# A change to a kernel

A Trainium2 kernel in raw Bass. Each change is traced through the code before it is run; then its result is given, and at the end why.

## The reference

~~~python
import numpy as np
import jax
import jax.numpy as jnp
def _softmax(x, axis=-1):
    return jax.nn.softmax(x, axis=axis)
def _gelu(x):
    return jax.nn.gelu(x, approximate=True)
def _silu(x):
    return jax.nn.silu(x)
def _sigmoid(x):
    return jax.nn.sigmoid(x)
def _layernorm(x, axis=-1, eps=1e-05):
    m = jnp.mean(x, axis=axis, keepdims=True)
    v = jnp.var(x, axis=axis, keepdims=True)
    return (x - m) / jnp.sqrt(v + eps)
def _scatter_add(tgt, idx, src, axis=0):
    return tgt.at[idx].add(src)
def _segment_sum(src, seg, n):
    return jax.ops.segment_sum(src, seg, n)
kernel_name = 'mk_gnn_resnorm_d1_gnn_r32_89f8e5'
def setup_inputs(seed: int=0):
    np.random.seed(seed)
    _w = jnp.asarray
    def _rec_inputs():
        import jax
        import jax.numpy as jnp
        _gk = jax.random.key(seed)
        x = -0.0002117 + 1 * jax.random.normal(jax.random.fold_in(_gk, 1), (10000, 512), jnp.float32)
        src = jax.random.randint(jax.random.fold_in(_gk, 2), (10000,), 0, 10000, jnp.int32)
        dst = jnp.minimum((10000 * jax.random.uniform(jax.random.fold_in(_gk, 3), (10000,)) ** 2.0).astype(jnp.int32), 9999)
        _o = jnp.argsort(dst, stable=True)
        src = src[_o]
        dst = dst[_o]
        return (x, src, dst)
    x, src, dst = _rec_inputs()
    def _L0_gnn_setup():
        import jax, jax.numpy as jnp
        import numpy as np
        from functools import partial
        N_NODES = 50000
        N_EDGES = 5000
        D = 512
        N_LAYERS = 8
        LN_EPS = 1e-05
        def _layer_norm(x, g, b):
            mu = jnp.mean(x, axis=-1, keepdims=True)
            var = jnp.mean(jnp.square(x - mu), axis=-1, keepdims=True)
            return (x - mu) * jax.lax.rsqrt(var + LN_EPS) * g + b
        key = jax.random.key(seed)
        ks = jax.random.split(key, 4)
        features = jax.random.normal(ks[0], (N_NODES, D), dtype=jnp.float32)
        src = jax.random.randint(ks[1], (N_EDGES,), 0, N_NODES, dtype=jnp.int64)
        dst = jax.random.randint(ks[2], (N_EDGES,), 0, N_NODES, dtype=jnp.int64)
        Ws = jax.random.normal(ks[3], (N_LAYERS, D, D), dtype=jnp.float32) * (1.0 / np.sqrt(D))
        bs = jnp.zeros((N_LAYERS, D), dtype=jnp.float32)
        ln_g = jnp.ones((N_LAYERS, D), dtype=jnp.float32)
        ln_b = jnp.zeros((N_LAYERS, D), dtype=jnp.float32)
        return {'features': features, 'src': src, 'dst': dst, 'Ws': Ws, 'bs': bs, 'ln_g': ln_g, 'ln_b': ln_b}
    _L0_gnn_all = _L0_gnn_setup()
    _L0_gnn_in = {k: v for k, v in _L0_gnn_all.items() if k in ('Ws', 'bs', 'ln_g', 'ln_b')}
    del _L0_gnn_all
    return {'x': x, 'src': src, 'dst': dst, 'L0_gnn_Ws': _L0_gnn_in['Ws'], 'L0_gnn_bs': _L0_gnn_in['bs'], 'L0_gnn_ln_g': _L0_gnn_in['ln_g'], 'L0_gnn_ln_b': _L0_gnn_in['ln_b']}
def reference(x, src, dst, L0_gnn_Ws, L0_gnn_bs, L0_gnn_ln_g, L0_gnn_ln_b):
    import jax
    import jax.numpy as jnp
    def _L0_gnn_ref(features, src, dst, Ws, bs, ln_g, ln_b):
        import jax, jax.numpy as jnp
        import numpy as np
        from functools import partial
        N_NODES = 50000
        N_EDGES = 5000
        D = 512
        N_LAYERS = 8
        LN_EPS = 1e-05
        def _layer_norm(x, g, b):
            mu = jnp.mean(x, axis=-1, keepdims=True)
            var = jnp.mean(jnp.square(x - mu), axis=-1, keepdims=True)
            return (x - mu) * jax.lax.rsqrt(var + LN_EPS) * g + b
        n = features.shape[0]
        ones_e = jnp.ones(src.shape[0], dtype=features.dtype)
        deg_out = jnp.clip(jax.ops.segment_sum(ones_e, src, num_segments=n), 1.0)
        deg_in = jnp.clip(jax.ops.segment_sum(ones_e, dst, num_segments=n), 1.0)
        norm_out = jax.lax.rsqrt(deg_out)[:, None]
        norm_in = jax.lax.rsqrt(deg_in)[:, None]
        def layer(h, params):
            W, b, g, beta = params
            h = h * norm_out
            agg = jax.ops.segment_sum(h[src], dst, num_segments=n)
            agg = agg * norm_in
            out = agg @ W + b
            out = _layer_norm(out, g, beta)
            out = jax.nn.gelu(out, approximate=False)
            return (out, None)
        h, _ = jax.lax.scan(layer, features, (Ws, bs, ln_g, ln_b))
        return h
    x = _layernorm(x + _L0_gnn_ref(x, src, dst, L0_gnn_Ws, L0_gnn_bs, L0_gnn_ln_g, L0_gnn_ln_b), axis=-1)
    return x
_drawn_inputs = setup_inputs
def setup_inputs(seed=0):
    import zlib
    import numpy as np
    out = dict(_drawn_inputs(seed))
    spreads = {'L0_gnn_bs': (0.0, 0.1), 'L0_gnn_ln_g': (1.0, 0.2), 'L0_gnn_ln_b': (0.0, 0.1)}
    factors = {}
    for name, (base, spread) in spreads.items():
        noise = np.random.default_rng([zlib.crc32(name.encode()), seed]).standard_normal(out[name].shape)
        drawn = base * np.exp(spread * noise) if base else spread * noise
        out[name] = jnp.asarray(drawn.astype(out[name].dtype))
    for name, factor in factors.items():
        out[name] = (out[name] * factor).astype(out[name].dtype)
    return out
~~~

## The kernel

This version passes the check below. Parts that the changes do not touch are left out, as marked.

~~~python
import concourse.bass as bass
from concourse import mybir
from contextlib import ExitStack
N = 10000
E = 10000
D = 512
LAYERS = 8
EPS = 1e-5
P = 128
KB = D // P
ET = P - 1
NE = 80
NR = 80
PADDED = NR * P
GS = 5
UN = 2 * GS
FS = 8
COLS = 8
LEVELS = 3
SETS = LEVELS + 2
ITS_MIN, PAIRS_MIN = 3, 3
PRIME = 8
CT = 8
CE = CT * P
CH = NE // CT
HT = 16
G = 4
LOOKUPS = LEVELS + 3
FLY = 8
f32, f32r, i32, bf16 = mybir.dt.float32, mybir.dt.float32r, mybir.dt.int32, mybir.dt.bfloat16
ALU = mybir.AluOpType
ACT = mybir.ActivationFunctionType
def done(n):
    return n + PRIME
def straight(q):
    return q < CH or q % 3 == 2
def copied(q):
    return sum(not straight(i) for i in range(q))
def copy_no(a):
    return [q for q in range(LOOKUPS * CH) if not straight(q)][a]
def build(nc, x, src, dst, dst_prev, dst_row, Ws, bs, ln_g, ln_b, out):
    hbuf = nc.dram_tensor("h_rows", (PADDED, D), f32).ap()
    outs_d = nc.dram_tensor("out_degrees", (PADDED, COLS), f32).ap()
    ctx = ExitStack()
    with ctx:
        def sb(n, s, d=f32):
            return ctx.enter_context(nc.sbuf_tensor(n, s, d))
        def sem(n):
            return ctx.enter_context(nc.semaphore(n))
        agg_t = sb("agg_t", [P, KB, PADDED])
        w_hi = sb("w_hi", [P, KB, D], f32r)
        w_lo = sb("w_lo", [P, KB, D], f32r)
        w_raw = sb("w_raw", [P, 2, D])
        b_rows = sb("b_rows", [2, D], f32r)
        zcol = sb("zcol", [P, KB])
        b_raw = w_raw
        bet = sb("bet", [P, D])
        s_hi = sb("s_hi", [P, 2, KB, P], f32r)
        s_lo = sb("s_lo", [P, 2, KB, P], f32r)
        b_high = s_hi[0:2, 0, :, :].rearrange("p a b -> p (a b)")
        rows = sb("rows", [P, GS, D])
        gam = rows[:, 4, :]
        sel = sb("sel", [P, 2, P])
        iota = sb("iota", [P, P])
        ones2 = sb("ones2", [2, P], f32r)
        negm = sb("negm", [2, 1])
        idx_now = sb("idx_now", [P, NE + GS], i32)
        idx_h = sb("idx_h", [P, NE + GS], i32)
        idx_f = sb("idx_f", [P, NR], i32)
        wgt = sb("wgt", [P, NE + 2])
        rel = sb("rel", [P, NE + 2])
        q0 = sb("q0", [1, NE], i32)
        pairs_t = sb("pairs_t", [1, LAYERS], i32)
        its_t = sb("its_t", [1, LAYERS], i32)
        base_p = sb("base_p", [1, LAYERS], i32)
        base_i = sb("base_i", [1, LAYERS], i32)
        slot = sb("slot", [P, UN], i32)
        slot2 = sb("slot2", [P, 2 * FS], i32)
        stats = sb("stats", [P, FS, 6])
        mv = sb("mv", [P, FS, 2])
        var = sb("var", [P, FS])
        rstd = sb("rstd", [P, FS])
        mhalf = sb("mhalf", [P, 1])
        ps_g = ctx.enter_context(nc.psum_tensor("ps_a", [P, GS, KB, P], f32))
        ps_a = [ps_g[:, i, :, :] for i in range(GS)]
        ps_y = [ctx.enter_context(nc.psum_tensor(f"ps_y{i}", [P, D], f32)) for i in range(2)]
        ps_z = ctx.enter_context(nc.psum_tensor("ps_z", [P, D], f32))
        ps_l = [ps_g[:, 2 * i:2 * i + 2, :, :].rearrange("p a k n -> p (a k n)") for i in range(2)]
        ps_f = [ps_g[:, i, :, :].rearrange("p k n -> p (k n)") for i in range(GS)]
        ps_r = [ps_f[4], ps_y[0]]
        class Space:
            at = 0
        def view(flat, shape, d):
            if d is not f32:
                flat = flat.bitcast(d)
            if len(shape) == 3:
                flat = flat.rearrange("p (a b) -> p a b", b=shape[2])
            if len(shape) == 4:
                flat = flat.rearrange("p (a b c) -> p a b c", b=shape[2], c=shape[3])
            if len(shape) == 5:
                flat = flat.rearrange("p (a b c d) -> p a b c d", b=shape[2], c=shape[3], d=shape[4])
            return flat
        def words(shape, d):
            size = 1
            for n in shape[1:]:
                size *= n
            return size * (2 if d is bf16 else 4) // 4
        def part(shape, d=f32):
            n = words(shape, d)
            flat = agg_t[:, :, :].rearrange("p k n -> p (k n)")[0:shape[0], Space.at:Space.at + n]
            Space.at += n
            return view(flat, shape, d)
        def lent(home, at, shape, d=f32):
            return view(home[0:shape[0], at:at + words(shape, d)], shape, d)
        w_raw_f = w_raw[:, :, :].rearrange("p a n -> p (a n)")
        rows_f = rows[:, :, :].rearrange("p a n -> p (a n)")
        src_i = part([P, NE], i32)
        dst_i = part([P, NE], i32)
        prev_i = part([P, NE], i32)
        hilo_i = part([P, 4, NE], i32)
        hilo = part([P, 4, NE], bf16)
        ramp = lent(w_raw_f, 0, [P, P, G], bf16)
        zero_row = part([P, D])
        node_i = part([NR, P], i32)
        iota_i = part([P, P], i32)
        valid = part([NR, P])
        ones = part([P, P])
        before_p = part([P, P])
        before_b = part([P, P], bf16)
        upto_b = part([P, P], bf16)
        ones_b = part([P, P], bf16)
        ident_f = part([P, P])
        ident_b = part([P, P], bf16)
        ones_r = lent(rows_f, 0, [P, (SETS + 1) * P])
        outs, ins = part([NR, P]), part([NR, P])
        outs_c = lent(rows_f, 768, [NR, P, COLS])
        deg_i = part([NR, P], i32)
        deg_h = part([NR, 2, P], bf16)
        flags_b = part([NR, P], bf16)
        only = part([NR, P])
        sets = part([NR, SETS, P])
        cls = part([NR, SETS, P])
        scans = part([NR, SETS, P])
        row_ends = part([NR, SETS])
        row_sums = part([NR, SETS])
        row_past = part([NR, SETS])
        before = part([NR, SETS])
        totals, reach = part([1, SETS]), part([1, SETS])
        rank_i = part([NR, P], i32)
        fidx = part([NR, P])
        rank_h = part([NR, 2, P], bf16)
        dtab = lent(rows_f, 1792, [P, NE, COLS])
        look = part([P, LOOKUPS, NE])
        flag_e = part([P, NE])
        flag_c = part([P, 2, CT], bf16)
        hot_c = part([P, 2, CT // G, NR, G], bf16)
        sets_of = part([P, NE])
        deg_e, root_e, wgt_e = part([P, NE]), part([P, NE]), part([P, NE])
        is_new = part([P, NE])
        keep = part([P, SETS, NE], bf16)
        col_sum, col_scan, pos = [part([P, SETS, NE]) for _ in range(3)]
        target, tile_f, lost = part([P, NE]), part([P, NE]), part([P, NE])
        spot_b = part([P, 2, NE], bf16)
        pieces = part([P, 7, NE], bf16)
        stage = part([P, 2, CE], bf16)
        masked = part([P, 2, CE], bf16)
        got_i = part([P, 4, NE], i32)
        got_w = part([P, 3, NE])
        new_i = part([P, NE], i32)
        new_b = part([P, NE], bf16)
        sum_q, scan_q = part([1, NE]), part([1, NE])
        ends = part([1, SETS])
        its_f, cnt_f = part([1, SETS]), part([1, SETS])
        limits = part([1, SETS, NE // UN])
        cnt_i = part([1, SETS], i32)
        lay_f = part([1, 4, LAYERS])
        src_hi, src_lo = part([P, NE // G, NR, G], bf16), part([P, NE // G, P, G], bf16)
        spot = Space.at
        dst_hi, dst_lo = part([P, NE // G, NR, G], bf16), part([P, NE // G, P, G], bf16)
        after, Space.at = Space.at, spot
        src_hi_t = part([NR, NE * P], bf16)
        src_lo_t = part([P, NE * P], bf16)
        spot = Space.at = max(after, Space.at)
        dst_hi_t = part([NR, NE * P], bf16)
        dst_lo_t = part([P, NE * P], bf16)
        after, Space.at = Space.at, spot
        put_hi, put_lo = part([P, 2 * CT // G, NR, G], bf16), part([P, 2 * CT // G, P, G], bf16)
        put_v = part([P, 2 * CT // G, 7, NR, G], bf16)
        assert Space.at <= after
        Space.at = after
        assert Space.at <= KB * PADDED, Space.at
        Space.at = 0
        xs = part([P, FS, D])
        hf = part([P, FS, D])
        of = part([P, FS, D])
        hot_ok = sem("one_hots_made")
        hist_ok = sem("histograms_done")
        turn_ok = sem("one_hots_turned")
        turned = sem("turned_one_hots_kept")
        val_ok = sem("lookup_values_ready")
        lk_ok = sem("lookup_rows_out")
        lk_ev = sem("lookup_rows_copied")
        mk_ok = sem("lookup_rows_masked")
        rd_ok = sem("lookup_rows_summed")
        fl_ev = sem("lookup_sums_kept")
        sc_in = sem("flagged_one_hots_made")
        sc_ok = sem("flagged_chunk_added")
        sums_ok = sem("row_sums_made")
        pre_ok = sem("prefix_done")
        fid_ok = sem("final_index_made")
        fidt_ok = sem("final_index_transposed")
        keep_ok = sem("edge_sets_marked")
        place_ok = sem("places_summed")
        outs_ok = sem("out_degrees_made")
        outs_st = sem("out_degrees_stored")
        dg_in = [sem(f"out_degrees_in{k}") for k in range(FLY)]
        deg_ok = sem("degree_products_made")
        root_ok = sem("degree_roots_made")
        put_in = sem("edge_values_made")
        put_ok = sem("edge_values_placed")
        news_ok = sem("new_marks_placed")
        rel_ok = sem("edge_places_summed")
        v_step = sem("vector_steps")
        p_step = sem("pool_setup_steps")
        rows_clear = sem("zero_row_made")
        h_clear = sem("h_cleared")
        prev_in = sem("dst_prev_in")
        tick = sem("pool_ticks")
        cp_idx = sem("index_copied")
        setup_ok = sem("setup_done")
        g_in = [sem(f"rows_gathered{k}") for k in range(GS)]
        sel_ok = sem("selection_made")
        ix_ok = sem("gather_indices_ready")
        now_ok = sem("indices_switched")
        agg_ok = sem("tile_summed")
        ev_ok = sem("sums_kept")
        edge_ok = sem("first_column_added")
        raw_in = [sem(f"w_chunk_in{k}") for k in range(2)]
        b_in = sem("bias_in")
        gb_in = sem("gamma_beta_in")
        w_ok = sem("w_chunk_split")
        b_ok = sem("bias_split")
        hi_ok = sem("high_half_made")
        lo_ok = sem("low_half_made")
        y_ok = sem("product_done")
        st_ok = sem("stats_made")
        sturn_ok = sem("src_one_hots_turned")
        sturned = sem("turned_src_one_hots_kept")
        act_tick = sem("act_ticks")
        dve_tick = sem("dve_ticks")
        mv_ok = sem("mean_var_made")
        var_ok = sem("var_eps_made")
        rs_ok = sem("rstd_made")
        t_ok = sem("centred")
        u_ok = sem("normalised")
        h_ok = sem("gelu_done")
        h_st = [sem(f"h_stored{k}") for k in range(2)]
        pe_tick = sem("pe_ticks")
        sp_tick = sem("sp_ticks")
        wh_ok = sem("w_high_made")
        bh_ok = sem("bias_high_made")
        v_tail = sem("tail_cleared")
        zero_ok = sem("column_cleared")
        xf_in = [sem(f"x_tile_in{k}") for k in range(FS)]
        hf_in = [sem(f"h_tile_in{k}") for k in range(FS)]
        f_sum = sem("residual_added")
        f_st = sem("final_stats")
        f_mv = sem("final_mean_var")
        f_ve = sem("final_var_eps")
        f_rs = sem("final_rstd")
        f_o = sem("final_rows_made")
        o_st = [sem(f"out_stored{k}") for k in range(FS)]
        o_last = sem("out_tail_stored")
        block = ctx.enter_context(nc.Block())
        def layer_counts(eng, L):
            own = bass.ds(L, 1)
            pairs = eng.value_load(pairs_t[0:1, own], min_val=0, max_val=NR // 2 - PAIRS_MIN) + PAIRS_MIN
            its = eng.value_load(its_t[0:1, own], min_val=0, max_val=NE // UN - ITS_MIN) + ITS_MIN
            pb = eng.value_load(base_p[0:1, own], min_val=0, max_val=LAYERS * NR // 2)
            ib = eng.value_load(base_i[0:1, own], min_val=0, max_val=LAYERS * NE // UN)
            return pairs, its, pb, ib
        def all_tiles(eng):
            last = LAYERS - 1
            pairs = eng.value_load(pairs_t[0:1, last:last + 1], min_val=0, max_val=NR // 2 - PAIRS_MIN) + PAIRS_MIN
            pb = eng.value_load(base_p[0:1, last:last + 1], min_val=0, max_val=LAYERS * NR // 2)
            return pb * 2 + pairs * 2
        FULL = N // P
        TAIL = N - FULL * P
        FLOOP = FULL // FS * FS
        @block.sync
        def _(sp):
            sp.dma_start(dst_i, dst).then_inc(h_st[1], 16)
            sp.dma_start(src_i, src).then_inc(h_st[0], 16)
            sp.dma_start(prev_i, dst_prev).then_inc(prev_in, 16)
            sp.wait_ge(rows_clear, 1)
            sp.dma_start(hbuf.rearrange("(a p) n -> p a n", p=P),
                         zero_row.unsqueeze(1).to_broadcast([P, NR, D])).then_inc(h_clear, 16)
            sp.wait_ge(outs_ok, 1)
            sp.dma_start(outs_d.rearrange("(a b) c -> a b c", b=P), outs_c).then_inc(outs_st, 16)
            sp.wait_ge(h_clear, 16)
            sp.wait_ge(setup_ok, 1)
            with sp.Fori(0, LAYERS) as L:
                pairs, its, pb, ib = layer_counts(sp, L)
                base = pb * 2
                for q in range(KB):
                    sp.wait_ge(w_ok, done(L * KB + q - 1))
                    sp.sem_inc(sp_tick, 1)
                    if q == 0:
                        sp.wait_ge(b_ok, done(L))
                        sp.sem_inc(sp_tick, 1)
                    sp.dma_start(w_raw[:, q % 2, :], Ws[bass.ds(L, 1), q * P:(q + 1) * P, :]
                                 .rearrange("a p n -> p (a n)")).then_inc(raw_in[q % 2], 16)
                sp.wait_ge(w_ok, done(L * KB + KB))
                sp.sem_inc(sp_tick, 1)
                sp.dma_start(b_raw[0:2, 0, :], bs[bass.ds(L, 1), :].rearrange("a n -> (a n)")
                             .partition_broadcast(2)).then_inc(b_in, 16)
                sp.wait_ge(u_ok, done(base))
                sp.sem_inc(sp_tick, 1)
                sp.wait_ge(agg_ok, done(ib * UN + its * UN))
                sp.sem_inc(sp_tick, 1)
                sp.dma_start(gam, ln_g[bass.ds(L, 1), :].rearrange("a n -> (a n)")
                             .partition_broadcast(P)).then_inc(gb_in, 16)
                sp.dma_start(bet[:, :], ln_b[bass.ds(L, 1), :].rearrange("a n -> (a n)")
                             .partition_broadcast(P)).then_inc(gb_in, 16)
                with sp.Fori(0, pairs) as pair:
                    c = pair * 2
                    for k in range(2):
                        j = base + c
                        sp.wait_ge(h_ok, done(j + k + 1))
                        sp.sem_inc(sp_tick, 1)
                        sp.dma_start(hbuf[bass.ds((c + k) * P, P), :], rows[:, 2 + k, :])\
                          .then_inc(h_st[k], 16)
            sp.wait_ge(lo_ok, done(all_tiles(sp)))
            sp.sem_inc(sp_tick, 1)
            def load(t, k, n):
                if not isinstance(t, int):
                    sp.wait_ge(f_o, done(t + k - FS + 1))
                    sp.sem_inc(sp_tick, 1)
                sp.dma_start(xs[0:n, k, :], x[bass.ds((t + k) * P, n), :]).then_inc(xf_in[k], 16)
            def store(t, k, n):
                sp.wait_ge(f_o, done(t + k + 1))
                sp.sem_inc(sp_tick, 1)
                sp.dma_start(out[bass.ds((t + k) * P, n), :], of[0:n, k, :])\
                  .then_inc(o_st[k] if n == P else o_last, 16)
            for k in range(FS):
                load(0, k, P)
            with sp.Fori(0, (FLOOP - FS) // FS) as group:
                t = group * FS
                for k in range(FS):
                    store(t, k, P)
                    load(t + FS, k, P)
            for k in range(FS):
                store(FLOOP - FS, k, P)
                if FLOOP + k < FULL:
                    sp.dma_start(xs[:, k, :], x[(FLOOP + k) * P:(FLOOP + k + 1) * P, :]).then_inc(xf_in[k], 16)
                elif FLOOP + k == FULL:
                    sp.dma_start(xs[0:TAIL, k, :], x[FULL * P:N, :]).then_inc(xf_in[k], 16)
            for k in range(FULL - FLOOP):
                store(FLOOP, k, P)
            store(FLOOP, FULL - FLOOP, TAIL)
            for k in range(FS):
                sp.wait_ge(o_st[k], 16 * (FLOOP // FS + (FLOOP + k < FULL)))
            sp.wait_ge(o_last, 16)
        @block.gpsimd
        def _(pool):
            g = nc.gpsimd
            for s in (rs_ok, var_ok, cp_idx, lo_ok):
                pool.sem_inc(s, PRIME)
            g.iota(ramp, pattern=[[1, P], [0, G]], base=0, channel_multiplier=0,
                   allow_small_or_imprecise_dtypes=True).then_inc(p_step, 1)
            g.memset(zero_row, 0.0).then_inc(rows_clear, 1)
            g.memset(ident_f, 0.0).then_inc(p_step, 1)
            g.memset(ones, 1.0).then_inc(p_step, 1)
            g.memset(before_p, 1.0).then_inc(p_step, 1)
            g.iota(node_i, pattern=[[1, P]], base=0, channel_multiplier=P).then_inc(p_step, 1)
            g.iota(iota_i, pattern=[[1, P]], base=0, channel_multiplier=0).then_inc(p_step, 1)
            pool.wait_ge(p_step, 6)
            g.affine_select(out=ident_f, in_=ident_f, compare_op=ALU.not_equal, fill=1.0, base=0,
                            pattern=[[-1, P]], channel_multiplier=1).then_inc(p_step, 1)
            g.affine_select(out=before_p, in_=before_p, compare_op=ALU.is_gt, fill=0.0, base=0,
                            pattern=[[1, P]], channel_multiplier=-1).then_inc(p_step, 1)
            g.memset(mhalf[:, :], -0.5).then_inc(p_step, 1)
            g.memset(negm[:, :], -1.0).then_inc(p_step, 1)
            pool.wait_ge(p_step, 10)
            g.affine_select(out=negm[:, :], in_=negm[:, :], compare_op=ALU.not_equal, fill=0.0, base=0,
                            pattern=[[0, 1]], channel_multiplier=1).then_inc(p_step, 1)
            g.tensor_copy(ident_b, ident_f).then_inc(p_step, 1)
            g.tensor_copy(before_b, before_p).then_inc(p_step, 1)
            g.tensor_copy(ones_b, ones).then_inc(p_step, 1)
            g.tensor_tensor(upto_b, before_p, ident_f, ALU.add).then_inc(p_step, 1)
            pool.wait_ge(h_st[0], 16)
            pool.wait_ge(outs_st, 16)
            for t in range(NE):
                if t >= FLY:
                    pool.wait_ge(dg_in[t % FLY], 16 * (t // FLY))
                pool.wait_ge(mk_ok, t // 2 + 1)
                g.indirect_dma_start(out=dtab[:, t, :], out_offset=None, in_=outs_d[:, :],
                                     in_offset=bass.IndirectOffsetOnAxis(ap=src_i[:, t:t + 1], axis=0))\
                 .then_inc(dg_in[t % FLY], 16)
            pool.wait_ge(setup_ok, 1)
            def sum_stage(L, table, its, ib):
                with pool.Fori(0, its) as group:
                    i = ib * UN + group * UN
                    for k in range(UN):
                        if k % GS == 0:
                            pool.wait_ge(ix_ok, ib * 2 + L + group * 2 + k // GS + 1)
                            pool.sem_inc(tick, 1)
                        pool.wait_ge(agg_ok, done(i + k - GS + 1))
                        pool.sem_inc(tick, 1)
                        g.indirect_dma_start(out=rows[:, k % GS, :], out_offset=None, in_=table[:, :],
                                             in_offset=bass.IndirectOffsetOnAxis(ap=slot[:, k:k + 1], axis=0))\
                         .then_inc(g_in[k % GS], 16)
            def low(j, c, k):
                pool.wait_ge(hi_ok, done(j + 1))
                pool.sem_inc(tick, 1)
                g.tensor_tensor(s_lo[:, k, :, :], agg_t[:, :, bass.ds(c * P, P)], s_hi[:, k, :, :].bitcast(f32),
                                ALU.subtract).then_inc(lo_ok, 1)
            def inverse(j, k):
                pool.wait_ge(mv_ok, done(j + 1))
                pool.sem_inc(tick, 1)
                g.tensor_scalar(var[:, k:k + 1], mv[:, k, 1:2], EPS, None, ALU.add).then_inc(var_ok, 1)
                pool.wait_ge(var_ok, done(j + 1))
                g.tensor_tensor(rstd[:, k:k + 1], var[:, k:k + 1], mhalf[:, :], ALU.pow).then_inc(rs_ok, 1)
            def w_stage(pairs, pb):
                base, nb = pb * 2, pairs * 2
                low(base, 0, 0)
                low(base + 1, 1, 1)
                with pool.Fori(0, pairs - 1) as pair:
                    c = pair * 2
                    for k in range(2):
                        low(base + c + k + 2, c + k + 2, k)
                        inverse(base + c + k, k)
                inverse(base + nb - 2, 0)
                inverse(base + nb - 1, 1)
            def stored(n):
                for k in range(2):
                    pool.wait_ge(h_st[k], 16 + n * 8)
                    pool.sem_inc(tick, 1)
            pairs, its, pb, ib = layer_counts(pool, 0)
            sum_stage(0, x, its, ib)
            w_stage(pairs, pb)
            with pool.Fori(1, LAYERS) as L:
                pairs, its, pb, ib = layer_counts(pool, L)
                stored(pb * 2)
                sum_stage(L, hbuf, its, ib)
                w_stage(pairs, pb)
            stored(all_tiles(pool))
            IDX1 = 0
            def indices(t, half):
                g.tensor_copy(slot2[:, half * FS:half * FS + FS], idx_f[:, bass.ds(t, FS)]).then_inc(cp_idx, 1)
                pool.wait_ge(cp_idx, done(IDX1 + t // FS + 1) if isinstance(t, int) else done(IDX1 + 1) + t // FS)
                pool.sem_inc(tick, 1)
            def gather(t, k, n, half):
                if not isinstance(t, int) or t > 0:
                    pool.wait_ge(f_sum, done(t + k - FS + 1))
                    pool.sem_inc(tick, 1)
                g.indirect_dma_start(out=hf[0:n, k, :], out_offset=None, in_=hbuf[:, :],
                                     in_offset=bass.IndirectOffsetOnAxis(
                                         ap=slot2[0:n, half * FS + k:half * FS + k + 1], axis=0))\
                 .then_inc(hf_in[k], 16)
            def rstd_of(t, k, n):
                pool.wait_ge(f_ve, done(t + k + 1))
                g.tensor_tensor(rstd[0:n, k:k + 1], var[0:n, k:k + 1], mhalf[0:n, :], ALU.pow).then_inc(f_rs, 1)
            pool.sem_inc(f_rs, PRIME)
            indices(0, 0)
            for k in range(FS):
                gather(0, k, P, 0)
            def group_of(t, half):
                indices(t + FS, half)
                for k in range(FS):
                    gather(t + FS, k, P, half)
                    rstd_of(t, k, P)
            LATER = FLOOP // FS - 2
            group_of(0, 1)
            with pool.Fori(0, LATER // 2) as group:
                for half in range(2):
                    group_of((group * 2 + half + 1) * FS, half)
            assert LATER % 2 == 1
            group_of(LATER * FS, 0)
            indices(FLOOP, 1)
            for k in range(FS):
                if FLOOP + k <= FULL:
                    gather(FLOOP, k, P if FLOOP + k < FULL else TAIL, 1)
                rstd_of(FLOOP - FS, k, P)
            for k in range(FULL - FLOOP + 1):
                rstd_of(FLOOP, k, P if FLOOP + k < FULL else TAIL)
        @block.vector
        def _(dve):
            v = nc.vector
            for s in (w_ok, b_ok, mv_ok, t_ok, u_ok, edge_ok, st_ok, f_sum, f_st, f_mv, f_o):
                dve.sem_inc(s, PRIME)
            steps = [0]
            def link(ins):
                steps[0] += 1
                ins.then_inc(v_step, 1)
                dve.wait_ge(v_step, steps[0])
            v.memset(ones2[:, :].bitcast(f32), 1.0).then_inc(v_step, 1)
            v.memset(zcol[:, :], 0.0).then_inc(v_step, 1)
            v.memset(idx_now[:, NE:], 0.0).then_inc(v_step, 1)
            v.memset(idx_h[:, NE:], 0.0).then_inc(v_step, 1)
            v.memset(wgt[:, NE:], 0.0).then_inc(v_step, 1)
            v.memset(rel[:, NE:], 0.0).then_inc(v_step, 1)
            v.memset(row_past, 0.0).then_inc(v_step, 1)
            v.memset(outs_c, 0.0).then_inc(v_step, 1)
            steps[0] += 8
            dve.wait_ge(v_step, steps[0])
            for arrived, ends_i, n in ((h_st[1], dst_i, 2), (h_st[0], src_i, 0)):
                dve.wait_ge(arrived, 16)
                link(v.tensor_scalar(hilo_i[:, n, :], ends_i, 7, None, ALU.logical_shift_right))
                link(v.tensor_scalar(hilo_i[:, n + 1, :], ends_i, P - 1, None, ALU.bitwise_and))
                link(v.tensor_copy(hilo[:, n:n + 2, :], hilo_i[:, n:n + 2, :]))
            def packed(values):
                return values.rearrange("p (a b) -> p a b", b=G)
            dve.wait_ge(p_step, 1)
            for n, high, low in ((2, dst_hi, dst_lo), (0, src_hi, src_lo)):
                for c in range(NE // HT):
                    own, packs = slice(c * HT, c * HT + HT), slice(c * HT // G, (c + 1) * HT // G)
                    for hot, digit, digits in ((high, n, NR), (low, n + 1, P)):
                        form = [P, HT // G, digits, G]
                        v.tensor_tensor(hot[:, packs, :, :], ramp[:, 0:digits, :].unsqueeze(1).to_broadcast(form),
                                        packed(hilo[:, digit, own]).unsqueeze(2).to_broadcast(form), ALU.is_equal)\
                         .then_inc(hot_ok, 1)
            dve.wait_ge(p_step, 15)
            v.tensor_copy(iota[:, :], iota_i).then_inc(v_step, 1)
            v.memset(ones_r, 1.0).then_inc(v_step, 1)
            v.tensor_scalar(valid, node_i, float(N), None, ALU.is_lt).then_inc(v_step, 1)
            steps[0] += 3
            dve.wait_ge(prev_in, 16)
            link(v.tensor_tensor(is_new, dst_i, prev_i, ALU.not_equal))
            link(v.tensor_scalar(sets_of, dst_i, float(N), None, ALU.is_lt))
            link(v.tensor_copy(pieces[:, 0, :], hilo[:, 0, :]))
            link(v.scalar_tensor_tensor(pieces[:, 1, :], hilo[:, 1, :], 2.0, is_new, ALU.mult, ALU.add))
            dve.wait_ge(hist_ok, 1)
            link(v.tensor_copy(ins, ps_y[1][0:NR, 0:P]))
            link(v.tensor_copy(deg_i, ins))
            link(v.tensor_scalar(rank_i, deg_i, P - 1, None, ALU.bitwise_and))
            link(v.tensor_copy(deg_h[:, 0, :], rank_i))
            link(v.tensor_scalar(deg_i, deg_i, 7, None, ALU.logical_shift_right))
            link(v.tensor_copy(deg_h[:, 1, :], deg_i))
            link(v.scalar_tensor_tensor(sets[:, SETS - 1, :], ins, 0.0, valid, ALU.is_gt, ALU.mult))
            dve.wait_ge(hist_ok, 2)
            link(v.tensor_copy(outs, ps_z[0:NR, 0:P]))
            link(v.scalar_tensor_tensor(only, outs, 0.0, valid, ALU.is_gt, ALU.mult))
            v.scalar_tensor_tensor(flags_b, only, float(P), deg_h[:, 0, :], ALU.mult, ALU.add).then_inc(val_ok, 1)
            v.tensor_copy(outs_c[:, :, 0], outs).then_inc(outs_ok, 1)
            link(v.tensor_tensor(sets[:, SETS - 2, :], only, sets[:, SETS - 1, :], ALU.mult))
            def mask(q):
                n, c = divmod(q, CH)
                low = dst_lo_t if n <= LEVELS else src_lo_t
                own = slice(c * CE, c * CE + CE)
                if straight(q):
                    dve.wait_ge(lk_ok, q + 1)
                    seen = ps_l[q % 2]
                else:
                    dve.wait_ge(lk_ev, copied(q) + 1)
                    seen = stage[:, copied(q) % 2, :]
                if q >= 2:
                    dve.wait_ge(rd_ok, q - 1)
                v.tensor_tensor(masked[:, q % 2, :], seen, low[:, own], ALU.mult).then_inc(mk_ok, 1)
            def take(q):
                n, c = divmod(q, CH)
                own = slice(c * CT, c * CT + CT)
                dve.wait_ge(rd_ok, q + 1)
                if n < LEVELS:
                    link(v.tensor_scalar(flag_c[:, q % 2, :], ps_r[q % 2][:, 0:CT], float(P), None, ALU.is_ge))
                v.tensor_copy(look[:, n, own], ps_r[q % 2][:, 0:CT]).then_inc(fl_ev, 1)
                if n < LEVELS:
                    if q >= 2:
                        dve.wait_ge(sc_ok, q - 1)
                    form = [P, CT // G, NR, G]
                    v.tensor_tensor(hot_c[:, q % 2, :, :, :], src_hi[:, c * CT // G:(c + 1) * CT // G, :, :],
                                    packed(flag_c[:, q % 2, :]).unsqueeze(2).to_broadcast(form), ALU.mult)\
                     .then_inc(sc_in, 1)
            def lookup(n):
                for q in range(n * CH, n * CH + CH):
                    mask(q)
                    if q > n * CH:
                        take(q - 1)
                take(n * CH + CH - 1)
# ... lines 580 to 600 left out
            link(v.tensor_copy(totals, ps_y[1][0:1, 8:8 + SETS]))
            link(v.tensor_tensor(scans, scans, before.unsqueeze(2).to_broadcast([NR, SETS, P]), ALU.add))
            link(v.tensor_tensor(scans, scans, cls, ALU.mult))
            link(v.tensor_reduce(fidx, scans.rearrange("p a b -> p b a"), mybir.AxisListType.X, ALU.add))
# ... lines 605 to 649 left out
            for n, (f, least, own, base) in enumerate(((cnt_f, PAIRS_MIN, pairs_t, base_p),
                                                       (its_f, ITS_MIN, its_t, base_i))):
                link(v.tensor_copy(lay_f[:, n, 0:LAYERS - SETS + 1],
                                   f[:, 0:1].to_broadcast([1, LAYERS - SETS + 1])))
                link(v.tensor_copy(lay_f[:, n, LAYERS - SETS + 1:LAYERS], f[:, 1:SETS]))
                link(v.tensor_tensor_scan(lay_f[:, 2 + n, :], ones_r[0:1, 0:LAYERS], lay_f[:, n, :], 0.0,
# ... lines 656 to 676 left out
            for c in range(CH):
# ... lines 678 to 682 left out
                for hot, n, digits in ((put_lo, 1, P), (put_hi, 0, NR)):
                    form = [P, CT // G, digits, G]
                    v.tensor_tensor(hot[:, packs, :, :], ramp[:, 0:digits, :].unsqueeze(1).to_broadcast(form),
                                    packed(spot_b[:, n, own]).unsqueeze(2).to_broadcast(form), ALU.is_equal)\
                     .then_inc(v_step, 1)
                steps[0] += 2
                dve.wait_ge(v_step, steps[0])
                for h in range(CT // G):
                    form = [P, 7, NR, G]
                    mine = slice(c * CT + h * G, c * CT + h * G + G)
                    v.tensor_tensor(put_v[:, packs.start + h, :, :, :],
                                    put_hi[:, packs.start + h, :, :].unsqueeze(1).to_broadcast(form),
                                    pieces[:, :, mine].unsqueeze(2).to_broadcast(form), ALU.mult)\
                     .then_inc(put_in, 1)
            dve.wait_ge(put_ok, CH)
# ... lines 698 to 713 left out
            def select(i, k):
                v.tensor_scalar(sel[:, k % 2, :], iota[:, :], rel[:, bass.ds(i, 1)], wgt[:, bass.ds(i, 1)],
                                ALU.is_equal, ALU.mult).then_inc(sel_ok, 1)
            def indices(t, half):
                v.tensor_copy(slot[:, half * GS:half * GS + GS], idx_now[:, bass.ds(t, GS)]).then_inc(ix_ok, 1)
            def zero_tail(nb):
                v.tensor_copy(agg_t[:, :, bass.ds((nb - 2) * P, 2 * P)],
                              zcol[:, :].unsqueeze(2).to_broadcast([P, KB, 2 * P])).then_inc(v_tail, 1)
            def sum_stage(L, its, pb, ib, nb):
                base = pb * 2
# ... lines 724 to 765 left out
            def centre(j, k):
                dve.wait_ge(y_ok, done(j + 1))
                v.bn_stats(stats[:, k, :], ps_y[k][:, :]).then_inc(st_ok, 1)
                dve.wait_ge(st_ok, done(j + 1))
                dve.sem_inc(dve_tick, 1)
                v.bn_aggr(mv[:, k, :], stats[:, k, :]).then_inc(mv_ok, 1)
                dve.wait_ge(h_ok, done(j - 1))
                dve.wait_ge(mv_ok, done(j + 1))
                dve.sem_inc(dve_tick, 1)
                v.scalar_tensor_tensor(rows[:, k, :], ps_y[k][:, :], mv[:, k, 0:1], gam,
                                       ALU.subtract, ALU.mult).then_inc(t_ok, 1)
            def scale(j, k):
                dve.wait_ge(t_ok, done(j + 1))
                dve.sem_inc(dve_tick, 1)
                dve.wait_ge(rs_ok, done(j + 1))
                v.scalar_tensor_tensor(rows[:, k, :], rows[:, k, :], rstd[:, k:k + 1], bet[:, :],
                                       ALU.mult, ALU.add).then_inc(u_ok, 1)
# ... lines 783 to 800 left out
            def width(n):
                return P if n < FULL else TAIL
            def step(t, k, first=False):
                end = isinstance(t, int)
                if not end or t + k + 2 <= FULL:
                    t2, k2 = t + (k + 2) // FS * FS, (k + 2) % FS
                    n2 = width(t + k + 2) if end else P
                    add(t2, k2, n2)
                if not end or t + k + 1 <= FULL:
                    mean(t + (k + 1) // FS * FS, (k + 1) % FS, width(t + k + 1) if end else P)
                if not end or t + k + 2 <= FULL:
                    spread(t2, k2, n2)
                result(t, k, width(t + k) if end else P, first)
            def add(t, k, n):
                for arrived in (xf_in, hf_in):
                    dve.wait_ge(arrived[k], t * (16 // FS) + 16)
                    dve.sem_inc(dve_tick, 1)
                v.tensor_tensor(xs[0:n, k, :], xs[0:n, k, :], hf[0:n, k, :], ALU.add).then_inc(f_sum, 1)
            def spread(t, k, n):
                dve.wait_ge(f_sum, done(t + k + 1))
                v.bn_stats(stats[0:n, k, :], xs[0:n, k, :]).then_inc(f_st, 1)
            def mean(t, k, n):
                dve.wait_ge(f_st, done(t + k + 1))
                dve.sem_inc(dve_tick, 1)
                v.bn_aggr(mv[0:n, k, :], stats[0:n, k, :]).then_inc(f_mv, 1)
            def result(t, k, n, first):
                dve.wait_ge(f_mv, done(t + k + 1))
                dve.sem_inc(dve_tick, 1)
                dve.wait_ge(f_rs, done(t + k + 1))
                dve.sem_inc(dve_tick, 1)
                if not first:
                    dve.wait_ge(o_st[k], t * (16 // FS))
                    dve.sem_inc(dve_tick, 1)
                v.tensor_scalar(of[0:n, k, :], xs[0:n, k, :], mv[0:n, k, 0:1], rstd[0:n, k:k + 1],
                                ALU.subtract, ALU.mult).then_inc(f_o, 1)
# ... lines 836 to 856 left out
            def copy(q):
                c = copied(q)
                act.wait_ge(lk_ok, q + 1)
                if c >= 2:
                    act.wait_ge(mk_ok, copy_no(c - 2) + 1)
                a.activation(stage[:, c % 2, :], ps_l[q % 2], ACT.Copy).then_inc(lk_ev, 1)
            def turn(m):
                table = (src_hi_t, src_lo_t)[m % 2]
                rows_n = (NR, P)[m % 2]
                act.wait_ge(sturn_ok, m + 1)
                a.activation(table[:, m // 2 * D:m // 2 * D + D], ps_z[0:rows_n, :], ACT.Copy).then_inc(sturned, 1)
# ... lines 868 to 877 left out
            def hold(s, n):
                act.wait_ge(s, n)
                act.sem_inc(act_tick, 1)
            act.wait_ge(setup_ok, 1)
            def sum_stage(its, pb, ib):
                hold(lo_ok, done(pb * 2))
                with act.Fori(0, its) as group:
                    t = group * UN
                    for k in range(UN):
                        i = ib * UN + t
                        r0 = act.value_load(q0[0:1, bass.ds(t + k, 1)], min_val=0, max_val=N + 1)
                        hold(agg_ok, done(i + k + 1))
                        hold(ev_ok, done(i + k))
                        a.activation(agg_t[:, :, bass.ds(r0 + 1, P - 1)], ps_a[k % GS][:, :, 1:P], ACT.Copy)\
                         .then_inc(ev_ok, 1)
            def high(j, c, k):
                hold(y_ok, done(j - 1))
                a.activation(s_hi[:, k, :, :], agg_t[:, :, bass.ds(c * P, P)], ACT.Copy).then_inc(hi_ok, 1)
            def gelu(j, j_pair, k):
                hold(u_ok, done(j + 1))
                hold(h_st[k], j_pair * 8 + 16)
                a.activation(rows[:, 2 + k, :], rows[:, k, :], ACT.Gelu).then_inc(h_ok, 1)
# ... lines 900 to 920 left out
            def add_eps(t, k, n):
                hold(f_mv, done(t + k + 1))
                a.activation(var[0:n, k:k + 1], mv[0:n, k, 1:2], ACT.Copy, bias=EPS).then_inc(f_ve, 1)
# ... lines 924 to 933 left out
            def count(c, high, low, acc, ready):
                pe.wait_ge(hot_ok, ready + 2 * c + 2)
                for t in range(c * HT, c * HT + HT):
                    m = mm(acc[0:NR, 0:P], high[:, t // G, :, t % G], low[:, t // G, :, t % G], start=t == 0, stop=t == NE - 1)
                if c == NE // HT - 1:
                    m.then_inc(hist_ok, 1)
            def turn_dst(u):
                for k, (hot, rows_n) in enumerate(((dst_hi, NR), (dst_lo, P))):
                    if u > 0:
                        pe.wait_ge(turned, 2 * u + k - 1)
                    for j in range(CT):
                        m = mm(ps_l[k][0:rows_n, j * P:j * P + P], hot[:, (u * CT + j) // G, :, j % G], ident_b,
                               start=True, stop=True)
                    m.then_inc(turn_ok, 1)
            def turn_src(m_no):
                hot, rows_n = ((src_hi, NR), (src_lo, P))[m_no % 2]
                if m_no > 0:
                    pe.wait_ge(sturned, m_no)
                for j in range(KB):
                    m = mm(ps_z[0:rows_n, j * P:j * P + P], hot[:, m_no // 2, :, j], ident_b,
                           start=True, stop=True)
                m.then_inc(sturn_ok, 1)
# ... lines 956 to 980 left out
            def sum_up(q):
                pe.wait_ge(mk_ok, q + 1)
                if q >= 2:
                    pe.wait_ge(fl_ev, q - 1)
                for j in range(CT):
                    m = mm(ps_r[q % 2][:, j:j + 1], masked[:, q % 2, j * P:j * P + P], ones_b[:, 0:1],
                           start=True, stop=True)
                m.then_inc(rd_ok, 1)
            def add_up(q):
                pe.wait_ge(sc_in, q + 1)
                for j in range(CT):
                    t = q % CH * CT + j
                    m = mm(ps_y[1][0:NR, 0:P], hot_c[:, q % 2, j // G, :, j % G], src_lo[:, t // G, :, t % G],
                           start=t == 0, stop=t == NE - 1)
                m.then_inc(sc_ok, 1)
# ... lines 996 to 1011 left out
            def ranks():
                pe.wait_ge(sums_ok, 1)
                mm(ps_y[1][0:NR, 0:SETS], before_p[0:NR, 0:NR], row_sums, start=True, stop=False)
                mm(ps_y[1][0:NR, 0:SETS], ones[0:NR, 0:NR], row_past, start=False, stop=True).then_inc(pre_ok, 1)
                mm(ps_y[1][0:1, 8:8 + SETS], ones[0:NR, 0:1], row_sums, start=True, stop=True).then_inc(pre_ok, 1)
                pe.wait_ge(fid_ok, 1)
                nc.tensor.transpose(ps_y[1][:, P:P + NR], fidx, ident_f[0:NR, 0:NR]).then_inc(fidt_ok, 1)
            def places():
                pe.wait_ge(keep_ok, 1)
                marks = keep.rearrange("p a b -> p (a b)")
                mm(ps_y[1][:, 0:SETS * NE], before_b, marks, start=True, stop=True).then_inc(place_ok, 1)
                mm(ps_z[:, 0:SETS * NE], ones_b, marks, start=True, stop=True).then_inc(place_ok, 1)
# ... lines 1024 to 1085 left out
def kernel(x, src, dst, L0_gnn_Ws, L0_gnn_bs, L0_gnn_ln_g, L0_gnn_ln_b):
# ... lines 1087 to 1089 left out
    def tiles(e):
        flat = np.full(NE * ET, N, e.dtype)
        flat[:E] = e
        laid = np.full((P, NE), N, e.dtype)
        laid[:ET] = flat.reshape(NE, ET).T
        return laid
# ... lines 1096 to 1101 left out
    args = [nc.dram_tensor(k, v.shape, mybir.dt.from_np(v.dtype), kind="ExternalInput").ap()
            for k, v in arrays.items()]
    args.append(nc.dram_tensor("out_0", (N, D), f32, kind="ExternalOutput").ap())
# ... lines 1105 to 1107 left out
~~~

## The check

Each version is built for the chip and then run in the instruction-level simulator with its race detector on. The run must end, and the outputs must be finite and agree with the reference within bounds. A version can fail by a data race, a semaphore race, a deadlock, NaN or inf, wrong values, a read of memory that it has not written, or a refusal by the build. The simulator fills memory that was never written with NaN and refuses most reads of bytes that still belong to an earlier tile.

## Change 1, to the kernel above

~~~diff
--- before.py
+++ after.py
@@ -120,7 +120,6 @@
         hilo_i = part([P, 4, NE], i32)
         hilo = part([P, 4, NE], bf16)
         ramp = lent(w_raw_f, 0, [P, P, G], bf16)
-        zero_row = part([P, D])
         node_i = part([NR, P], i32)
         iota_i = part([P, P], i32)
         valid = part([NR, P])
@@ -222,8 +221,6 @@
         rel_ok = sem("edge_places_summed")
         v_step = sem("vector_steps")
         p_step = sem("pool_setup_steps")
-        rows_clear = sem("zero_row_made")
-        h_clear = sem("h_cleared")
         prev_in = sem("dst_prev_in")
         tick = sem("pool_ticks")
         cp_idx = sem("index_copied")
@@ -292,12 +289,8 @@
             sp.dma_start(dst_i, dst).then_inc(h_st[1], 16)
             sp.dma_start(src_i, src).then_inc(h_st[0], 16)
             sp.dma_start(prev_i, dst_prev).then_inc(prev_in, 16)
-            sp.wait_ge(rows_clear, 1)
-            sp.dma_start(hbuf.rearrange("(a p) n -> p a n", p=P),
-                         zero_row.unsqueeze(1).to_broadcast([P, NR, D])).then_inc(h_clear, 16)
             sp.wait_ge(outs_ok, 1)
             sp.dma_start(outs_d.rearrange("(a b) c -> a b c", b=P), outs_c).then_inc(outs_st, 16)
-            sp.wait_ge(h_clear, 16)
             sp.wait_ge(setup_ok, 1)
             with sp.Fori(0, LAYERS) as L:
                 pairs, its, pb, ib = layer_counts(sp, L)
@@ -368,7 +361,6 @@
                 pool.sem_inc(s, PRIME)
             g.iota(ramp, pattern=[[1, P], [0, G]], base=0, channel_multiplier=0,
                    allow_small_or_imprecise_dtypes=True).then_inc(p_step, 1)
-            g.memset(zero_row, 0.0).then_inc(rows_clear, 1)
             g.memset(ident_f, 0.0).then_inc(p_step, 1)
             g.memset(ones, 1.0).then_inc(p_step, 1)
             g.memset(before_p, 1.0).then_inc(p_step, 1)
~~~

### Trace

1. Hunks, in order.
 - `zero_row` leaves the setup area, so every later `part` of that area starts 512 words lower.
 - Semaphores `rows_clear` and `h_clear` go.
 - SP loses the wait on `rows_clear`, the broadcast DMA of zeros over all 10240 rows of `hbuf`, and the wait `h_clear >= 16`.
 - Pool loses `g.memset(zero_row, 0.0)`.

2. Counts on the touched queues. Does the Pool wait `p_step >= 6` still hold? The increments before it are `ramp`, `ident_f`, `ones`, `before_p`, `node_i` and `iota_i`, six in all. The removed memset incremented `rows_clear` only, so the later waits at 10 and 15 keep their counts.

3. Space and overlays. Setup shrinks by 2 KiB per partition, and the asserts on `Space.at` lose no room. `ramp`, `ones_r`, `outs_c` and `dtab` use fixed offsets in `w_raw` and `rows`, so they do not move. A shift of 512 whole words leaves alignment unchanged.

4. Waits removed with the block. On SP, `outs_ok`, the `outs_d` store and `setup_ok` remain. `h_clear` also ordered the clearing before the first `hbuf` stores; with no clearing DMA there is no write left to order. No printed wait on either deleted name survives.

5. Who writes `hbuf` now? Only `sp.dma_start(hbuf[bass.ds((c + k) * P, P), :], rows[:, 2 + k, :])`, for `pairs` pairs in each layer. Layer L therefore writes rows 0 to 256*pairs-1. Readers are `sum_stage(L, hbuf, its, ib)` from layer 1 and the final gather through `idx_f`. `stored(pb * 2)` waits for the previous layer's stores, so rows inside that range are ordered.

6. How large is the range? `lay_f` gives layers 0 to 3 the count of set 0, and layers 4 to 7 sets 1 to 4. `sets[:, SETS - 1, :]` holds nodes with an in-edge, and `SETS - 2` those that also have an out-edge; the lookups evidently refine further. Estimated from the inputs: set 4 holds about 5580 nodes, set 3 about 3530, set 2 about 2610, set 1 about 2090 and set 0 about 1740. Layers 0 to 3 thus write near 1800 rows, and only layer 7 writes near 5600.

7. Do nodes without an in-edge read an unwritten row? `fidx` is the sum of `scans * cls`, which is 0 for a node of no class. That points to row 0, which every layer writes. Padding slots from `v.memset(idx_h[:, NE:], 0.0)` also go to row 0. For those this closes.

8. Do gathered edges always lie inside the layer's set? `its` counts whole groups of UN=10 tiles, 1270 edges, with a minimum of 3. Estimated edge ends are 3120, 3740, 4680, 6320 and 10000. Set 1 in layer 4 then gathers 3810 edges, or 5080 if its end passes 3810; set 2 in layer 5 gathers 5080. So edges belonging to the next set are gathered too.

9. Could padding separate the sets? NE * ET = 80 * 127 = 10160 slots for 10000 edges, leaving 160 spare. Padding four boundaries to 1270 cannot fit, so groups must mix sets. The placement lines are partly left out, but that capacity is printed.

10. Follow layer 5. About 400 gathered edges end at nodes of set 3 outside set 2. Their sources with in-edges belong to set 2, including nodes outside set 1, ranked about 2090 to 2610. Layer 4 wrote only set 1, about rows 0 to 2300. Sources ranked above that have never been stored. Layer 4 has the same trouble with set 1 sources above about 1792.

11. Does a zero weight or the gather avoid it? `select` builds zeros, but the gather reads whole rows by `slot` before any multiply, with no layer mask shown in `sum_stage` (partly left out). NaN times a zero of `sel` is NaN, which would also spoil valid columns of a mixed tile. The deleted DMA was what made those rows finite.

12. Final gather: layer 7 has written all rows up to the last rank, so `idx_f` is safe.

13. Weighing: semaphores, space and order close. The fault is the `hbuf` gather in a middle layer reaching rows no store has written, on every schedule. It is met first as a read of unwritten DRAM; NaN in the sums would be its consequence. A left-out mask of indices is the remaining doubt. The forecast is failure by an unwritten read.

Verdict before the run: it reads memory that it has not written, or goes out of bounds (chance of passing: 12 in 100).

### Result

The version produced NaN or inf.

~~~text
NonfiniteError: h_rows has 5632 nan elements, 8.59375% of the runs that the gather moves
~~~

## Why change 1 failed

Another version passed the same check. Against the failing version:

~~~diff
--- before.py
+++ after.py
@@ -120,6 +120,7 @@
         hilo_i = part([P, 4, NE], i32)
         hilo = part([P, 4, NE], bf16)
         ramp = lent(w_raw_f, 0, [P, P, G], bf16)
+        zero_row = part([P, D])
         node_i = part([NR, P], i32)
         iota_i = part([P, P], i32)
         valid = part([NR, P])
@@ -221,6 +222,8 @@
         rel_ok = sem("edge_places_summed")
         v_step = sem("vector_steps")
         p_step = sem("pool_setup_steps")
+        rows_clear = sem("zero_row_made")
+        h_clear = sem("h_cleared")
         prev_in = sem("dst_prev_in")
         tick = sem("pool_ticks")
         cp_idx = sem("index_copied")
@@ -291,6 +294,11 @@
             sp.dma_start(prev_i, dst_prev).then_inc(prev_in, 16)
             sp.wait_ge(outs_ok, 1)
             sp.dma_start(outs_d.rearrange("(a b) c -> a b c", b=P), outs_c).then_inc(outs_st, 16)
+            sp.wait_ge(outs_st, 16)
+            sp.wait_ge(rows_clear, 1)
+            sp.dma_start(hbuf.rearrange("(a p) n -> p a n", p=P),
+                         zero_row.unsqueeze(1).to_broadcast([P, NR, D])).then_inc(h_clear, 16)
+            sp.wait_ge(h_clear, 16)
             sp.wait_ge(setup_ok, 1)
             with sp.Fori(0, LAYERS) as L:
                 pairs, its, pb, ib = layer_counts(sp, L)
@@ -361,6 +369,7 @@
                 pool.sem_inc(s, PRIME)
             g.iota(ramp, pattern=[[1, P], [0, G]], base=0, channel_multiplier=0,
                    allow_small_or_imprecise_dtypes=True).then_inc(p_step, 1)
+            g.memset(zero_row, 0.0).then_inc(rows_clear, 1)
             g.memset(ident_f, 0.0).then_inc(p_step, 1)
             g.memset(ones, 1.0).then_inc(p_step, 1)
             g.memset(before_p, 1.0).then_inc(p_step, 1)
~~~

The message names `h_rows`, the DRAM tensor behind `hbuf`, as the gather reads it. 5632 NaN elements are 11 rows of D = 512, and 8.59375% is 11 of 128, which fits one gather of 128 rows (likely the reading; the message does not name the instruction).

With the clearing DMA gone, only `sp.dma_start(hbuf[bass.ds((c + k) * P, P), :], rows[:, 2 + k, :])` writes `hbuf`. A layer stores 256 rows per pair, for its own `pairs`. The next layer gathers in whole groups of UN = 10 tiles, `with pool.Fori(0, its) as group:`, so likely it also fetches edges of a larger set, whose sources rank above the rows stored so far. Those rows still hold the simulator's NaN fill.

The repair restores `zero_row`, its memset, and the broadcast DMA with `h_clear`, which SP completes before the layer loop. Every row is then defined, so this cures the read. It also places the clear after `outs_st`, which is not needed for this fault.

The rule, that unwritten memory is NaN, comes from the check. On a chip the rows would presumably hold whatever bits were there before. Finite values of unwanted edges would be multiplied by zeros of `sel` in the columns of other nodes, but NaN or inf bits would spoil those columns, so harm depends on the contents (not run).

The trace in hindsight. The cause was right; the check reported it as NaN rather than as an unwritten read. Steps 5 and 8 to 11 decided it: rows stored per layer against rows gathered. Step 13 and the verdict are wrong only in the kind of failure forecast, "an unwritten read"; "met first as a read of unwritten DRAM" holds, since the message finds the NaN in `h_rows` at the gather, before any sum. Step 9's "cannot fit" does not follow from the printed capacity alone, since paddings that summed to 160 or less would fit; it holds on step 8's estimates, where set 0 alone would need 3810 - 3120 = 690 slots. Step 10 looked at layers 4 and 5 only; by the trace's own estimates, 3 groups for set 0 also gather 3810 edges, which passes the end of set 1 at 3740 and so takes in edges whose sources may lie outside set 0, so layer 1 may be the first. Set sizes and edge ends were estimates, and placement lines are left out. The result settles the doubt about an index mask: unstored rows do get fetched.

To carry over. When an initial clear of a DRAM table is removed, compare the rows each pass stores with the rows the next gather fetches, including its rounding up to whole groups; a zero weight applied after the gather does not make an unwritten row safe.
